# Hand-synchronised five-engine GroupNorm and self-attention block with folded weights, split-fp16 matmuls and a pipeline over four images

A Trainium2 kernel in raw Bass, reviewed for correctness before it was run.

## The reference

~~~python
import numpy as np
import jax
import jax.numpy as jnp
def _softmax(x, axis=-1):
    return jax.nn.softmax(x, axis=axis)
def _gelu(x):
    return jax.nn.gelu(x, approximate=True)
def _silu(x):
    return jax.nn.silu(x)
def _sigmoid(x):
    return jax.nn.sigmoid(x)
def _layernorm(x, axis=-1, eps=1e-05):
    m = jnp.mean(x, axis=axis, keepdims=True)
    v = jnp.var(x, axis=axis, keepdims=True)
    return (x - m) / jnp.sqrt(v + eps)
def _scatter_add(tgt, idx, src, axis=0):
    return tgt.at[idx].add(src)
def _segment_sum(src, seg, n):
    return jax.ops.segment_sum(src, seg, n)
kernel_name = 'mk_conv_seq_d1_conv_nchw256_r2_f9725c'
def setup_inputs(seed: int=0):
    np.random.seed(seed)
    _w = jnp.asarray
    def _rec_inputs():
        import jax
        import jax.numpy as jnp
        _gk = jax.random.key(seed)
        x = -0.0002928 + 1 * jax.random.normal(jax.random.fold_in(_gk, 1), (4, 128, 32, 32), jnp.float32)
        return x
    x = _rec_inputs()
    def _L0_conv_setup():
        import jax, jax.numpy as jnp
        import numpy as np
        DIM = 128
        GROUPS = 32
        EPS = 1e-06
        key = jax.random.key(seed)
        ks = jax.random.split(key, 7)
        B, C, H, W = (4, DIM, 32, 32)
        s = 1.0 / np.sqrt(C)
        return {'x': jax.random.normal(ks[0], (B, C, H, W), dtype=jnp.float32), 'gamma': jnp.ones((C,), dtype=jnp.float32), 'beta': jnp.zeros((C,), dtype=jnp.float32), 'w_qkv': jax.random.normal(ks[1], (3 * C, C), dtype=jnp.float32) * s, 'b_qkv': jnp.zeros((3 * C,), dtype=jnp.float32), 'w_proj': jax.random.normal(ks[2], (C, C), dtype=jnp.float32) * s, 'b_proj': jnp.zeros((C,), dtype=jnp.float32)}
    _L0_conv_all = _L0_conv_setup()
    _L0_conv_in = {k: v for k, v in _L0_conv_all.items() if k in ('gamma', 'beta', 'w_qkv', 'b_qkv', 'w_proj', 'b_proj')}
    del _L0_conv_all
    return {'x': x, 'L0_conv_gamma': _L0_conv_in['gamma'], 'L0_conv_beta': _L0_conv_in['beta'], 'L0_conv_w_qkv': _L0_conv_in['w_qkv'], 'L0_conv_b_qkv': _L0_conv_in['b_qkv'], 'L0_conv_w_proj': _L0_conv_in['w_proj'], 'L0_conv_b_proj': _L0_conv_in['b_proj']}
def reference(x, L0_conv_gamma, L0_conv_beta, L0_conv_w_qkv, L0_conv_b_qkv, L0_conv_w_proj, L0_conv_b_proj):
    import jax
    import jax.numpy as jnp
    def _L0_conv_ref(x, gamma, beta, w_qkv, b_qkv, w_proj, b_proj):
        import jax, jax.numpy as jnp
        import numpy as np
        DIM = 128
        GROUPS = 32
        EPS = 1e-06
        B, C, H, W = x.shape
        N = H * W
        scale = jnp.asarray(C, x.dtype) ** 0.5
        h = x.reshape(B, GROUPS, C // GROUPS, N)
        mu = h.mean(axis=(2, 3), keepdims=True)
        var = h.var(axis=(2, 3), keepdims=True)
        h = (h - mu) * jax.lax.rsqrt(var + EPS)
        h = h.reshape(B, C, N) * gamma[None, :, None] + beta[None, :, None]
        qkv = jnp.einsum('oc,bcn->bon', w_qkv, h) + b_qkv[None, :, None]
        qkv = qkv.reshape(B, 3, C, N)
        q = qkv[:, 0].transpose(0, 2, 1)
        k = qkv[:, 1].transpose(0, 2, 1)
        v = qkv[:, 2].transpose(0, 2, 1)
        attn = jnp.einsum('bqc,bkc->bqk', q, k) / scale
        attn = jax.nn.softmax(attn, axis=-1)
        out = jnp.einsum('bqk,bkc->bqc', attn, v)
        out = out.transpose(0, 2, 1)
        out = jnp.einsum('oc,bcn->bon', w_proj, out) + b_proj[None, :, None]
        return x + out.reshape(B, C, H, W)
    def _gn(v, G=32, eps=1e-05):
        B_, C_, H_, W_ = v.shape
        g = v.reshape(B_, G, C_ // G, H_, W_)
        m = jnp.mean(g, axis=(2, 3, 4), keepdims=True)
        s = jnp.var(g, axis=(2, 3, 4), keepdims=True)
        return ((g - m) / jnp.sqrt(s + eps)).reshape(v.shape)
    def _ln_c(v, eps=1e-06):
        m = jnp.mean(v, axis=1, keepdims=True)
        s = jnp.var(v, axis=1, keepdims=True)
        return (v - m) / jnp.sqrt(s + eps)
    def _ln_t(v, eps=1e-05):
        m = jnp.mean(v, axis=-1, keepdims=True)
        s = jnp.var(v, axis=-1, keepdims=True)
        return (v - m) / jnp.sqrt(s + eps)
    def _to_tokens(v):
        B_, C_, H_, W_ = v.shape
        return v.reshape(B_, C_, H_ * W_).transpose(0, 2, 1)
    def _from_tokens(t, like):
        B_, C_, H_, W_ = like.shape
        return t.transpose(0, 2, 1).reshape(B_, C_, H_, W_)
    x = _L0_conv_ref(x, L0_conv_gamma, L0_conv_beta, L0_conv_w_qkv, L0_conv_b_qkv, L0_conv_w_proj, L0_conv_b_proj)
    return x
_drawn_inputs = setup_inputs
def setup_inputs(seed=0):
    import zlib
    import numpy as np
    out = dict(_drawn_inputs(seed))
    spreads = {'L0_conv_gamma': (1.0, 0.2),
     'L0_conv_beta': (0.0, 0.1),
     'L0_conv_b_qkv': (0.0, 0.1),
     'L0_conv_b_proj': (0.0, 0.1)}
    factors = {}
    for name, (base, spread) in spreads.items():
        noise = np.random.default_rng([zlib.crc32(name.encode()), seed]).standard_normal(out[name].shape)
        drawn = base * np.exp(spread * noise) if base else spread * noise
        out[name] = jnp.asarray(drawn.astype(out[name].dtype))
    for name, factor in factors.items():
        out[name] = (out[name] * factor).astype(out[name].dtype)
    return out
~~~

## The kernel

A first version; none has passed the check yet.

The kernel computes GroupNorm, single-head attention over 1024 positions, the output projection and the residual for four images, with every semaphore written by hand. It folds the query and key weights into one matrix and the value and projection weights into another. It scales both to fp16 range and carries each operand as a high and a low fp16 part, so that the matmuls keep close to fp32 accuracy. Image b's scores and softmax overlap the tail of image b-1 and the normalisation of image b+1, with a prologue that prepares the weights and image 0.

~~~python
from contextlib import ExitStack
import math
import concourse.bass as bass
from concourse import mybir
ALU = mybir.AluOpType
ACT = mybir.ActivationFunctionType
F32 = mybir.dt.float32
F16 = mybir.dt.float16
U32 = mybir.dt.uint32
AX_X = mybir.AxisListType.X
RMAX = bass.bass_isa.ReduceOp.max
ds = bass.ds
P = 128
B = 4
N = 1024
GROUP = 4
EPS = 1e-6
HALF = 512
TILES = N // P
CT = HALF // P
CHUNKS = N // HALF
T_LAG = 2
PV_LAG = T_LAG + CT
Z_BOUND = math.sqrt(GROUP * N)
T_MAX = 2.0
C_PER_A = T_MAX * P * Z_BOUND / T_MAX
V_MAX = 4.0
W_LOADS = 8
TINY = 1e-30
LOG2_P = 10
SUM_MAX = float(N * 2 ** LOG2_P)
def attention_block(nc, x, gamma, beta, w_qkv, b_qkv, w_proj, b_proj, out):
    x_d = x.rearrange("b c h w -> b c (h w)")
    out_d = out.rearrange("b c h w -> b c (h w)")
    col = lambda v: v.rearrange("(c a) -> c a", a=1)
    esc_factor = 1.0 / (T_MAX * math.sqrt(P))
    with ExitStack() as ctx:
        def sb(name, shape, dt=F32):
            return ctx.enter_context(nc.sbuf_tensor(name, shape, dt))
        def pb(name, shape, dt=F32):
            return ctx.enter_context(nc.psum_tensor(name, shape, dt))
        def sem(name):
            return ctx.enter_context(nc.semaphore(name))
        x_sb = sb("x_sb", [P, B * N])
        wqkv_sb = sb("wqkv_sb", [P, 3, P])
        wp_sb = sb("wp_sb", [P, P])
        gamma_c = sb("gamma_c", [P, 1])
        gamma_row = sb("gamma_row", [P, P])
        beta_c = sb("beta_c", [P, 1])
        bq_c = sb("bq_c", [P, 1])
        bv_c = sb("bv_c", [P, 1])
        bp_c = sb("bp_c", [P, 1])
        ident32 = sb("ident32", [P, P])
        ident16 = sb("ident16", [P, P], F16)
        ones16 = sb("ones16", [P, P], F16)
        zero32 = sb("zero32", [P, P])
        group_avg = sb("group_avg", [P, P])
        group_sum = sb("group_sum", [P, P // GROUP])
        minus_half = sb("minus_half", [P, 1])
        wpT = sb("wpT", [P, P])
        a_raw = sb("a_raw", [P, P])
        w_raw = sb("w_raw", [P, P])
        a_mat = sb("a_mat", [P, P])
        w_mat = sb("w_mat", [P, P])
        c_raw = sb("c_raw", [P, 1])
        c_abs = sb("c_abs", [P, 1])
        ct = sb("ct", [P, 1])
        bo = sb("bo", [P, 1])
        wmax = sb("wmax", [P, 3])
        wmax_p = sb("wmax_p", [P, 2])
        wmax_all = sb("wmax_all", [P, 2])
        wmax_safe = sb("wmax_safe", [P, 2])
        winv = sb("winv", [P, 2])
        a_scaled = sb("a_scaled", [P, P])
        w_scaled = sb("w_scaled", [P, P])
        a_hi = sb("a_hi", [P, P], F16)
        a_lo = sb("a_lo", [P, P], F16)
        w_hi = sb("w_hi", [P, P], F16)
        w_lo = sb("w_lo", [P, P], F16)
        esc = sb("esc", [P, 1])
        neg_esc = sb("neg_esc", [P, 1])
        o_scale = sb("o_scale", [P, 1])
        bn = sb("bn", [P, 2, 6])
        chan_mv = sb("chan_mv", [P, 2])
        dev = sb("dev", [P, 1])
        var_in = sb("var_in", [P, 1])
        mean_g = sb("mean_g", [P, 1])
        var_eps = sb("var_eps", [P, 1])
        rstd = sb("rstd", [P, 1])
        z32 = sb("z32", [P, N])
        z_hi = sb("z_hi", [P, B * N], F16)
        z_lo = sb("z_lo", [P, B * N], F16)
        t_hi = sb("t_hi", [P, B * N], F16)
        t_lo = sb("t_lo", [P, B * N], F16)
        v_hi = sb("v_hi", [P, B * N], F16)
        v_lo = sb("v_lo", [P, B * N], F16)
        row_max = sb("row_max", [P, 2])
        exp_bias = sb("exp_bias", [P, 2])
        probs = sb("probs", [P, 2, N])
        p_hi = sb("p_hi", [P, 2, N], F16)
        p_lo = sb("p_lo", [P, 2, N], F16)
        row_sum = sb("row_sum", [P, CHUNKS, CT])
        rinv = sb("rinv", [P, CT])
        r_hi = sb("r_hi", [P, CT], F16)
        r_lo = sb("r_lo", [P, CT], F16)
        diag_hi = sb("diag_hi", [P, CT, P], F16)
        diag_lo = sb("diag_lo", [P, CT, P], F16)
        ptT = sb("ptT", [P, CHUNKS, 2, TILES, HALF], F16)
        r_sb = sb("r_sb", [P, HALF])
        attn = sb("attn", [P, HALF])
        out_sb = sb("out_sb", [P, B * N])
        scores = pb("scores", [P, 2, N])
        tr = pb("tr", [P, 2, N], F16)
        pv = pb("pv", [P, HALF])
        misc = pb("misc", [P, HALF])
        x_first = sem("x_first")
        x_rest = sem("x_rest")
        w_loaded = sem("w_loaded")
        zeroed = sem("zeroed")
        consts = sem("consts")
        const_dve = sem("const_dve")
        setup_pe = sem("setup_pe")
        setup_dve = sem("setup_dve")
        max_all = sem("max_all")
        bn_done = sem("bn_done")
        chan_ready = sem("chan_ready")
        mean_psum = sem("mean_psum")
        dev_ready = sem("dev_ready")
        var_ready = sem("var_ready")
        var_psum = sem("var_psum")
        mean_ready = sem("mean_ready")
        vareps_ready = sem("vareps_ready")
        rstd_ready = sem("rstd_ready")
        z_ready = sem("z_ready")
        zhi_ready = sem("zhi_ready")
        zlo_ready = sem("zlo_ready")
        t_psum = sem("t_psum")
        thi_ready = sem("thi_ready")
        tlo_ready = sem("tlo_ready")
        v_psum = sem("v_psum")
        vhi_ready = sem("vhi_ready")
        vlo_ready = sem("vlo_ready")
        xb_ready = sem("xb_ready")
        scores_ready = sem("scores_ready")
        max_ready = sem("max_ready")
        bias_ready = sem("bias_ready")
        exp_ready = sem("exp_ready")
        phi_ready = sem("phi_ready")
        plo_ready = sem("plo_ready")
        tr_hi = sem("tr_hi")
        tr_lo = sem("tr_lo")
        ptT_hi = sem("ptT_hi")
        ptT_lo = sem("ptT_lo")
        pv_ready = sem("pv_ready")
        rinv_ready = sem("rinv_ready")
        rhi_ready = sem("rhi_ready")
        rlo_ready = sem("rlo_ready")
        diag_ready = sem("diag_ready")
        r_psum = sem("r_psum")
        r_ready = sem("r_ready")
        attn_ready = sem("attn_ready")
        out_ready = sem("out_ready")
        stored = sem("stored")
        def wait(eng, s, value):
            if not isinstance(value, int) or value > 0:
                eng.wait_ge(s, value)
        def images(eng, body):
            body(0, prev=False, cur=True, nxt=True)
            with eng.Fori(1, B - 1) as b:
                body(b, prev=True, cur=True, nxt=True)
            body(B - 1, prev=True, cur=True, nxt=False)
            body(B, prev=True, cur=False, nxt=False)
        block = ctx.enter_context(nc.Block())
        @block.sync
        def _(sp):
            for half in range(2):
                cols = slice(half * HALF, (half + 1) * HALF)
                sp.dma_start(x_sb[:, cols], x_d[0, :, cols]).then_inc(x_first, 16)
            for b in range(1, B):
                sp.dma_start(x_sb[:, b * N:(b + 1) * N], x_d[b]).then_inc(x_rest, 16)
            for h in range(B * CHUNKS):
                b, c = divmod(h, CHUNKS)
                sp.wait_ge(out_ready, h + 1)
                sp.dma_start(out_d[b, :, c * HALF:(c + 1) * HALF],
                             out_sb[:, h * HALF:(h + 1) * HALF]).then_inc(stored, 16)
            sp.wait_ge(stored, 16 * B * CHUNKS)
        @block.gpsimd
        def _(pool):
            nc.gpsimd.memset(zero32[:], 0.0).then_inc(zeroed, 1)
            pool.wait_ge(zeroed, 1)
            nc.gpsimd.affine_select(out=ident32[:], in_=zero32[:], compare_op=ALU.not_equal, fill=1.0, base=0,
                                    pattern=[[-1, P]], channel_multiplier=1).then_inc(consts, 1)
            pool.wait_ge(setup_dve, 9)
            nc.gpsimd.partition_all_reduce(wmax_all[:], wmax_p[:], P, RMAX).then_inc(max_all, 1)
            def power(b):
                pool.wait_ge(vareps_ready, b + 1)
                nc.gpsimd.tensor_tensor(rstd[:], var_eps[:], minus_half[:], ALU.pow).then_inc(rstd_ready, 1)
            def z_low(b):
                pool.wait_ge(z_ready, b + 1)
                pool.wait_ge(zhi_ready, b + 1)
                nc.gpsimd.tensor_tensor(z_lo[:, ds(b * N, N)], z32[:], z_hi[:, ds(b * N, N)],
                                        ALU.subtract).then_inc(zlo_ready, 1)
            def p_low(b, s):
                g = b * TILES + s
                pool.wait_ge(exp_ready, g + 1)
                pool.wait_ge(phi_ready, g + 1)
                wait(pool, tr_lo, g - 1)
                nc.gpsimd.tensor_tensor(p_lo[:, s % 2], probs[:, s % 2], p_hi[:, s % 2],
                                        ALU.subtract).then_inc(plo_ready, 1)
            def residual(b, c):
                h = b * CHUNKS + c
                pool.wait_ge(attn_ready, h + 1)
                pool.wait_ge(xb_ready, b + 1)
                cols = ds(b * N + c * HALF, HALF)
                nc.gpsimd.tensor_tensor(out_sb[:, cols], attn[:], x_sb[:, cols], ALU.add).then_inc(out_ready, 1)
            power(0)
            z_low(0)
            def body(b, prev, cur, nxt):
                for s in range(TILES):
                    if cur:
                        p_low(b, s)
                    if prev and s in (2, 6):
                        residual(b - 1, s // CT)
                    if nxt and s == 3:
                        power(b + 1)
                    if nxt and s == 4:
                        z_low(b + 1)
            images(pool, body)
        @block.scalar
        def _(act):
            act.dma_start(wqkv_sb[:], w_qkv.rearrange("(t o) c -> o t c", t=3)).then_inc(w_loaded, 16)
            act.dma_start(wp_sb[:], w_proj).then_inc(w_loaded, 16)
            act.dma_start(gamma_c[:], col(gamma)).then_inc(w_loaded, 16)
            act.dma_start(beta_c[:], col(beta)).then_inc(w_loaded, 16)
            act.dma_start(bq_c[:], col(b_qkv[0:P])).then_inc(w_loaded, 16)
            act.dma_start(bv_c[:], col(b_qkv[2 * P:3 * P])).then_inc(w_loaded, 16)
            act.dma_start(bp_c[:], col(b_proj)).then_inc(w_loaded, 16)
            act.dma_start(gamma_row[:], gamma.rearrange("(a c) -> a c", a=1).broadcast_to([P, P])
                          ).then_inc(w_loaded, 16)
            def z_high(b):
                act.wait_ge(z_ready, b + 1)
                nc.scalar.activation(z_hi[:, ds(b * N, N)], z32[:], ACT.Copy).then_inc(zhi_ready, 1)
            def t_high(b, half):
                act.wait_ge(t_psum, b * 2 + half + 1)
                if half == 0:
                    act.wait_ge(setup_dve, 22)
                nc.scalar.activation(t_hi[:, ds(b * N + half * HALF, HALF)], misc[:], ACT.Identity,
                                     bias=ct[:]).then_inc(thi_ready, 1)
            def v_high(b, half):
                act.wait_ge(v_psum, b * 2 + half + 1)
                nc.scalar.activation(v_hi[:, ds(b * N + half * HALF, HALF)], misc[:], ACT.Copy
                                     ).then_inc(vhi_ready, 1)
            def exponentials(b, s):
                g = b * TILES + s
                act.wait_ge(bias_ready, g + 1)
                wait(act, plo_ready, g - 1)
                if s % CT == 0:
                    wait(act, rinv_ready, b * CHUNKS + s // CT - 1)
                nc.scalar.activation(probs[:, s % 2], scores[:, s % 2], ACT.Exp, bias=exp_bias[:, s % 2:s % 2 + 1],
                                     scale=esc[:], accum_out=row_sum[:, s // CT, s % CT:s % CT + 1]
                                     ).then_inc(exp_ready, 1)
                act.wait_ge(exp_ready, g + 1)
                wait(act, tr_hi, g - 1)
                nc.scalar.activation(p_hi[:, s % 2], probs[:, s % 2], ACT.Copy).then_inc(phi_ready, 1)
            def r_copy(b, c):
                h = b * CHUNKS + c
                act.wait_ge(r_psum, h + 1)
                wait(act, attn_ready, h)
                nc.scalar.activation(r_sb[:], misc[:], ACT.Copy).then_inc(r_ready, 1)
            z_high(0)
            t_high(0, 0)
            t_high(0, 1)
            def body(b, prev, cur, nxt):
                for s in range(TILES):
                    if cur:
                        exponentials(b, s)
                    if cur and s == 0:
                        v_high(b, 0)
                    if prev and s in (1, 5):
                        r_copy(b - 1, s // CT)
                    if cur and s == 2:
                        nc.scalar.activation(x_sb[:, ds(b * N, N)], x_sb[:, ds(b * N, N)], ACT.Identity,
                                             bias=bo[:]).then_inc(xb_ready, 1)
                    if cur and s == 4:
                        v_high(b, 1)
                    if nxt and s == 4:
                        z_high(b + 1)
                    if nxt and s in (6, 7):
                        t_high(b + 1, s - 6)
            images(act, body)
        @block.vector
        def _(dve):
            nc.vector.memset(minus_half[:], -0.5).then_inc(const_dve, 1)
            nc.vector.memset(ones16[:], 1.0).then_inc(const_dve, 1)
            dve.wait_ge(consts, 1)
            nc.vector.tensor_copy(ident16[:], ident32[:]).then_inc(const_dve, 1)
            nc.vector.tensor_reduce(group_sum[:], ident32[:].rearrange("p (g j) -> p g j", j=GROUP),
                                    AX_X, ALU.add).then_inc(const_dve, 1)
            dve.wait_ge(const_dve, 4)
            nc.vector.tensor_scalar(group_avg[:].rearrange("p (g j) -> p g j", j=GROUP),
                                    group_sum[:].unsqueeze(2).broadcast_to([P, P // GROUP, GROUP]),
                                    1.0 / GROUP, None, ALU.mult).then_inc(const_dve, 1)
            def channel_stats(b):
                if isinstance(b, int) and b == 0:
                    dve.wait_ge(x_first, 32)
                else:
                    dve.wait_ge(x_rest, 16 * (B - 1))
                for half in range(2):
                    nc.vector.bn_stats(bn[:, half, :], x_sb[:, ds(b * N + half * HALF, HALF)]).then_inc(bn_done, 1)
                dve.wait_ge(bn_done, b * 2 + 2)
                nc.vector.bn_aggr(chan_mv[:], bn[:].rearrange("p a f -> p (a f)")).then_inc(chan_ready, 1)
            def group_mean(b):
                dve.wait_ge(mean_psum, b + 1)
                dve.wait_ge(chan_ready, b + 1)
                nc.vector.tensor_tensor(dev[:], chan_mv[:, 0:1], misc[:, 0:1], ALU.subtract).then_inc(dev_ready, 1)
                dve.wait_ge(dev_ready, b + 1)
                nc.vector.scalar_tensor_tensor(out=var_in[:], in0=dev[:], scalar=dev[:], in1=chan_mv[:, 1:2],
                                               op0=ALU.mult, op1=ALU.add).then_inc(var_ready, 1)
                nc.vector.tensor_tensor(mean_g[:], chan_mv[:, 0:1], dev[:], ALU.subtract).then_inc(mean_ready, 1)
            def group_var(b):
                dve.wait_ge(var_psum, b + 1)
                nc.vector.tensor_scalar(var_eps[:], misc[:, 0:1], EPS, None, ALU.add).then_inc(vareps_ready, 1)
            def normalise(b):
                dve.wait_ge(rstd_ready, b + 1)
                dve.wait_ge(mean_ready, b + 1)
                wait(dve, zlo_ready, b)
                wait(dve, zhi_ready, b)
                nc.vector.tensor_scalar(z32[:], x_sb[:, ds(b * N, N)], mean_g[:], rstd[:], ALU.subtract, ALU.mult
                                        ).then_inc(z_ready, 1)
            def t_low(b, half):
                dve.wait_ge(thi_ready, b * 2 + half + 1)
                cols = ds(b * N + half * HALF, HALF)
                nc.vector.scalar_tensor_tensor(out=t_lo[:, cols], in0=misc[:], scalar=ct[:], in1=t_hi[:, cols],
                                               op0=ALU.add, op1=ALU.subtract).then_inc(tlo_ready, 1)
            def v_low(b, half):
                dve.wait_ge(vhi_ready, b * 2 + half + 1)
                cols = ds(b * N + half * HALF, HALF)
                nc.vector.tensor_tensor(v_lo[:, cols], misc[:], v_hi[:, cols], ALU.subtract).then_inc(vlo_ready, 1)
            def maxima(b, s):
                g = b * TILES + s
                dve.wait_ge(scores_ready, g + 1)
                nc.vector.tensor_reduce(row_max[:, s % 2:s % 2 + 1], scores[:, s % 2], AX_X, ALU.max
                                        ).then_inc(max_ready, 1)
                dve.wait_ge(max_ready, g + 1)
                wait(dve, exp_ready, g - 1)
                nc.vector.tensor_scalar(exp_bias[:, s % 2:s % 2 + 1], row_max[:, s % 2:s % 2 + 1], neg_esc[:],
                                        LOG2_P * math.log(2.0), ALU.mult, ALU.add).then_inc(bias_ready, 1)
            def take_transposes(b, i):
                g = b * TILES + i
                c, j = divmod(i, CT)
                h = b * CHUNKS + c
                if j == 0:
                    wait(dve, pv_ready, h - CHUNKS + 1)
                for part, (ready, taken) in enumerate(((tr_hi, ptT_hi), (tr_lo, ptT_lo))):
                    dve.wait_ge(ready, g + 1)
                    nc.vector.tensor_copy(
                        ptT[:, c, part, :, j * P:(j + 1) * P].bitcast(U32),
                        tr[:, part].bitcast(U32).rearrange("p (k q) -> p k q", k=TILES)).then_inc(taken, 1)
            def inverse_sums(b, c):
                h = b * CHUNKS + c
                dve.wait_ge(exp_ready, b * TILES + (c + 1) * CT)
                nc.vector.reciprocal(rinv[:], row_sum[:, c]).then_inc(rinv_ready, 1)
                dve.wait_ge(rinv_ready, h + 1)
                nc.vector.tensor_scalar(r_hi[:], rinv[:], SUM_MAX, None, ALU.mult).then_inc(rhi_ready, 1)
                dve.wait_ge(rhi_ready, h + 1)
                nc.vector.scalar_tensor_tensor(out=r_lo[:], in0=rinv[:], scalar=SUM_MAX, in1=r_hi[:],
                                               op0=ALU.mult, op1=ALU.subtract).then_inc(rlo_ready, 1)
                wait(dve, r_psum, h)
                dve.wait_ge(rlo_ready, h + 1)
                eye = ident16[:].unsqueeze(1).broadcast_to([P, CT, P])
                for diag, r in ((diag_hi, r_hi), (diag_lo, r_lo)):
                    nc.vector.tensor_tensor(diag[:], eye, r[:].unsqueeze(2).broadcast_to([P, CT, P]), ALU.mult
                                            ).then_inc(diag_ready, 1)
            def scale_output(b, c):
                h = b * CHUNKS + c
                dve.wait_ge(pv_ready, h + 1)
                dve.wait_ge(r_ready, h + 1)
                wait(dve, out_ready, h)
                nc.vector.scalar_tensor_tensor(out=attn[:], in0=pv[:], scalar=o_scale[:], in1=r_sb[:],
                                               op0=ALU.mult, op1=ALU.mult).then_inc(attn_ready, 1)
            channel_stats(0)
            group_mean(0)
            group_var(0)
            normalise(0)
            dve.wait_ge(w_loaded, 16 * W_LOADS)
            dve.wait_ge(setup_pe, 1)
            nc.vector.tensor_copy(wpT[:], scores[:, 0, 0:P]).then_inc(setup_dve, 1)
            dve.wait_ge(setup_pe, 2)
            nc.vector.tensor_copy(a_raw[:], scores[:, 0, HALF:HALF + P]).then_inc(setup_dve, 1)
            nc.vector.scalar_tensor_tensor(out=a_mat[:], in0=scores[:, 0, HALF:HALF + P], scalar=gamma_c[:],
                                           in1=gamma_row[:], op0=ALU.mult, op1=ALU.mult).then_inc(setup_dve, 1)
            dve.wait_ge(setup_pe, 3)
            nc.vector.tensor_copy(w_raw[:], scores[:, 1, 0:P]).then_inc(setup_dve, 1)
            nc.vector.tensor_scalar(w_mat[:], scores[:, 1, 0:P], gamma_c[:], None, ALU.mult).then_inc(setup_dve, 1)
            dve.wait_ge(setup_dve, 5)
            nc.vector.tensor_reduce(wmax[:, 0:1], a_mat[:], AX_X, ALU.max, apply_absolute_value=True
                                    ).then_inc(setup_dve, 1)
            nc.vector.tensor_reduce(wmax_p[:, 1:2], w_mat[:], AX_X, ALU.max, apply_absolute_value=True
                                    ).then_inc(setup_dve, 1)
            dve.wait_ge(setup_pe, 4)
            nc.vector.tensor_scalar(c_raw[:], scores[:, 1, HALF:HALF + 1], gamma_c[:], None, ALU.mult
                                    ).then_inc(setup_dve, 1)
            dve.wait_ge(setup_dve, 8)
            nc.vector.tensor_reduce(c_abs[:], c_raw[:], AX_X, ALU.max, apply_absolute_value=True
                                    ).then_inc(const_dve, 1)
            dve.wait_ge(const_dve, 6)
            nc.vector.scalar_tensor_tensor(out=wmax_p[:, 0:1], in0=c_abs[:], scalar=1.0 / C_PER_A, in1=wmax[:, 0:1],
                                           op0=ALU.mult, op1=ALU.max).then_inc(setup_dve, 1)
            dve.wait_ge(setup_pe, 5)
            nc.vector.tensor_tensor(bo[:], bp_c[:], pv[:, 0:1], ALU.add).then_inc(setup_dve, 1)
            dve.wait_ge(max_all, 1)
            nc.vector.tensor_scalar(wmax_safe[:], wmax_all[:], TINY, None, ALU.max).then_inc(setup_dve, 1)
            dve.wait_ge(setup_dve, 11)
            nc.vector.reciprocal(winv[:], wmax_safe[:]).then_inc(setup_dve, 1)
            nc.vector.tensor_scalar(esc[:], wmax_safe[:, 0:1], esc_factor, None, ALU.mult).then_inc(setup_dve, 1)
            nc.vector.tensor_scalar(neg_esc[:], wmax_safe[:, 0:1], -esc_factor, None, ALU.mult).then_inc(setup_dve, 1)
            nc.vector.tensor_scalar(o_scale[:], wmax_safe[:, 1:2], 1.0 / (V_MAX * SUM_MAX), None, ALU.mult
                                    ).then_inc(setup_dve, 1)
            dve.wait_ge(setup_dve, 15)
            nc.vector.tensor_scalar(a_scaled[:], a_mat[:], winv[:, 0:1], T_MAX, ALU.mult, ALU.mult
                                    ).then_inc(setup_dve, 1)
            nc.vector.tensor_scalar(w_scaled[:], w_mat[:], winv[:, 1:2], V_MAX, ALU.mult, ALU.mult
                                    ).then_inc(setup_dve, 1)
            nc.vector.tensor_scalar(ct[:], c_raw[:], winv[:, 0:1], T_MAX, ALU.mult, ALU.mult).then_inc(setup_dve, 1)
            dve.wait_ge(setup_dve, 18)
            nc.vector.tensor_copy(a_hi[:], a_scaled[:]).then_inc(setup_dve, 1)
            nc.vector.tensor_copy(w_hi[:], w_scaled[:]).then_inc(setup_dve, 1)
            dve.wait_ge(setup_dve, 20)
            nc.vector.tensor_tensor(a_lo[:], a_scaled[:], a_hi[:], ALU.subtract).then_inc(setup_dve, 1)
            nc.vector.tensor_tensor(w_lo[:], w_scaled[:], w_hi[:], ALU.subtract).then_inc(setup_dve, 1)
            t_low(0, 0)
            t_low(0, 1)
            def body(b, prev, cur, nxt):
                for s in range(TILES):
                    if cur:
                        maxima(b, s)
                    if prev and s < T_LAG:
                        take_transposes(b - 1, s + TILES - T_LAG)
                    if cur and s >= T_LAG:
                        take_transposes(b, s - T_LAG)
                    if prev and s in (0, 4):
                        inverse_sums(b - 1, s // CT)
                    if cur and s == 0:
                        v_low(b, 0)
                    if nxt and s == 1:
                        channel_stats(b + 1)
                    if prev and s in (1, 5):
                        scale_output(b - 1, s // CT)
                    if nxt and s == 2:
                        group_mean(b + 1)
                    if nxt and s == 3:
                        group_var(b + 1)
                        normalise(b + 1)
                    if cur and s == 4:
                        v_low(b, 1)
                    if nxt and s in (6, 7):
                        t_low(b + 1, s - 6)
            images(dve, body)
        @block.tensor
        def _(pe):
            def group_average(b, source, value, done):
                pe.wait_ge(source, b + 1)
                nc.tensor.matmul(misc[:, 0:1], group_avg[:], value, start=True, stop=True).then_inc(done, 1)
            def t_products(b, half):
                pe.wait_ge(zlo_ready, b + 1)
                if half:
                    pe.wait_ge(tlo_ready, b * 2 + 1)
                cols = ds(b * N + half * HALF, HALF)
                nc.tensor.matmul(misc[:], a_hi[:], z_hi[:, cols], start=True, stop=False)
                nc.tensor.matmul(misc[:], a_hi[:], z_lo[:, cols], start=False, stop=False)
                nc.tensor.matmul(misc[:], a_lo[:], z_hi[:, cols], start=False, stop=True).then_inc(t_psum, 1)
            def v_products(b, half):
                for k in range(CT):
                    cols = ds(b * N + (half * CT + k) * P, P)
                    dst = misc[:, k * P:(k + 1) * P]
                    nc.tensor.matmul(dst, z_hi[:, cols], w_hi[:], start=True, stop=False)
                    nc.tensor.matmul(dst, z_hi[:, cols], w_lo[:], start=False, stop=False)
                    last = nc.tensor.matmul(dst, z_lo[:, cols], w_hi[:], start=False, stop=True)
                last.then_inc(v_psum, 1)
            def score_tile(b, s):
                g = b * TILES + s
                pe.wait_ge(tlo_ready, b * 2 + s // CT + 1)
                wait(pe, exp_ready, g - 1)
                rows = ds(b * N + s * P, P)
                for half in range(2):
                    cols = ds(b * N + half * HALF, HALF)
                    dst = scores[:, s % 2, half * HALF:(half + 1) * HALF]
                    nc.tensor.matmul(dst, t_hi[:, rows], z_hi[:, cols], start=True, stop=False)
                    nc.tensor.matmul(dst, t_hi[:, rows], z_lo[:, cols], start=False, stop=False)
                    last = nc.tensor.matmul(dst, t_lo[:, rows], z_hi[:, cols], start=False, stop=True)
                last.then_inc(scores_ready, 1)
            def transposes(b, i):
                g = b * TILES + i
                for part, (src, ready, taken, done) in enumerate(((p_hi, phi_ready, ptT_hi, tr_hi),
                                                                  (p_lo, plo_ready, ptT_lo, tr_lo))):
                    pe.wait_ge(ready, g + 1)
                    wait(pe, taken, g)
                    for k in range(TILES):
                        last = nc.tensor.transpose(tr[:, part, k * P:(k + 1) * P],
                                                   src[:, i % 2, k * P:(k + 1) * P], ident16[:])
                    last.then_inc(done, 1)
            def pv_quarter(b, r):
                c, quarter = divmod(r, CT)
                h = b * CHUNKS + c
                if quarter == 0:
                    pe.wait_ge(ptT_hi, b * TILES + (c + 1) * CT)
                    pe.wait_ge(ptT_lo, b * TILES + (c + 1) * CT)
                    wait(pe, attn_ready, h)
                if c == 0 and quarter % 2 == 0:
                    pe.wait_ge(vlo_ready, b * 2 + quarter // 2 + 1)
                per = TILES // CT
                for k in range(quarter * per, (quarter + 1) * per):
                    keys = ds(b * N + k * P, P)
                    nc.tensor.matmul(pv[:], v_hi[:, keys], ptT[:, c, 0, k], start=(k == 0), stop=False)
                    nc.tensor.matmul(pv[:], v_hi[:, keys], ptT[:, c, 1, k], start=False, stop=False)
                    last = nc.tensor.matmul(pv[:], v_lo[:, keys], ptT[:, c, 0, k], start=False,
                                            stop=(k == TILES - 1))
                if quarter == CT - 1:
                    last.then_inc(pv_ready, 1)
            def spread_inverse(b, c):
                h = b * CHUNKS + c
                pe.wait_ge(diag_ready, 2 * h + 2)
                nc.tensor.matmul(misc[:], ones16[:], diag_hi[:].rearrange("p a b -> p (a b)"), start=True, stop=False)
                nc.tensor.matmul(misc[:], ones16[:], diag_lo[:].rearrange("p a b -> p (a b)"), start=False, stop=True
                                 ).then_inc(r_psum, 1)
            pe.wait_ge(consts, 1)
            pe.wait_ge(w_loaded, 16 * W_LOADS)
            nc.tensor.transpose(scores[:, 0, 0:P], wp_sb[:], ident32[:]).then_inc(setup_pe, 1)
            nc.tensor.matmul(scores[:, 0, HALF:HALF + P], wqkv_sb[:, 0], wqkv_sb[:, 1], start=True, stop=True
                             ).then_inc(setup_pe, 1)
            pe.wait_ge(setup_dve, 1)
            nc.tensor.matmul(scores[:, 1, 0:P], wqkv_sb[:, 2], wpT[:], start=True, stop=True).then_inc(setup_pe, 1)
            pe.wait_ge(const_dve, 5)
            group_average(0, chan_ready, chan_mv[:, 0:1], mean_psum)
            group_average(0, var_ready, var_in[:], var_psum)
            pe.wait_ge(setup_dve, 2)
            nc.tensor.matmul(scores[:, 1, HALF:HALF + 1], a_raw[:], beta_c[:], start=True, stop=False)
            nc.tensor.matmul(scores[:, 1, HALF:HALF + 1], wqkv_sb[:, 1], bq_c[:], start=False, stop=True
                             ).then_inc(setup_pe, 1)
            pe.wait_ge(setup_dve, 4)
            nc.tensor.matmul(pv[:, 0:1], w_raw[:], beta_c[:], start=True, stop=False)
            nc.tensor.matmul(pv[:, 0:1], wpT[:], bv_c[:], start=False, stop=True).then_inc(setup_pe, 1)
            pe.wait_ge(setup_dve, 22)
            pe.wait_ge(vareps_ready, 1)
            t_products(0, 0)
            t_products(0, 1)
            def body(b, prev, cur, nxt):
                for s in range(TILES):
                    if cur:
                        score_tile(b, s)
                    if cur and s == 0:
                        pe.wait_ge(tlo_ready, b * 2 + 2)
                        v_products(b, 0)
                    if prev and s == 1:
                        if cur:
                            pe.wait_ge(vlo_ready, b * 2 + 1)
                        spread_inverse(b - 1, 0)
                    if nxt and s == 2:
                        pe.wait_ge(vlo_ready, b * 2 + 1)
                        if prev:
                            pe.wait_ge(r_ready, b * CHUNKS - 1)
                        group_average(b + 1, chan_ready, chan_mv[:, 0:1], mean_psum)
                    if nxt and s == 3:
                        group_average(b + 1, var_ready, var_in[:], var_psum)
                    if cur and s == 4:
                        if nxt:
                            pe.wait_ge(vareps_ready, b + 2)
                        else:
                            pe.wait_ge(r_ready, b * CHUNKS - 1)
                        v_products(b, 1)
                    if prev and s == 5:
                        if cur:
                            pe.wait_ge(vlo_ready, b * 2 + 2)
                        else:
                            pe.wait_ge(r_ready, b * CHUNKS - 1)
                        spread_inverse(b - 1, 1)
                    if nxt and s == 6:
                        pe.wait_ge(vlo_ready, b * 2 + 2)
                        if prev:
                            pe.wait_ge(r_ready, b * CHUNKS)
                    if nxt and s in (6, 7):
                        t_products(b + 1, s - 6)
                    if prev and s < T_LAG:
                        transposes(b - 1, s + TILES - T_LAG)
                    if cur and s >= T_LAG:
                        transposes(b, s - T_LAG)
                    if prev and s < PV_LAG:
                        pv_quarter(b - 1, s + TILES - PV_LAG)
                    if cur and s >= PV_LAG:
                        pv_quarter(b, s - PV_LAG)
            images(pe, body)
_INS = ['x', 'L0_conv_gamma', 'L0_conv_beta', 'L0_conv_w_qkv', 'L0_conv_b_qkv', 'L0_conv_w_proj', 'L0_conv_b_proj']
_OUT = ((4, 128, 32, 32), 'float32')
def kernel(**inputs):
    import numpy as _np
    import concourse.bacc as _bacc
    from concourse import mybir as _mybir
    from concourse.bass_utils import run_bass_kernel_spmd as _run
    nc = _bacc.Bacc("TRN2", target_bir_lowering=False, num_devices=1)
    arrays, args = {}, []
    for name in _INS:
        a = _np.ascontiguousarray(inputs[name])
        arrays[f"in_{name}_dram"] = a
        args.append(nc.dram_tensor(f"in_{name}_dram", a.shape, _mybir.dt.from_np(a.dtype), kind="ExternalInput").ap())
    shape, dtype = _OUT
    out = nc.dram_tensor("out_0_dram", shape, _mybir.dt.from_np(_np.dtype(dtype)), kind="ExternalOutput").ap()
    attention_block(nc, *args, out)
    r = _run(nc, [arrays], core_ids=[0])
    return r.results[0]["out_0_dram"]
~~~

## The check

The check is the build for the chip, then a run in the instruction-level simulator with its race detector on. The run must end, and the outputs must be finite and agree with the reference within bounds. The ways it can end:

A. it passes
B. a data race: two accesses to the same memory (SBUF, PSUM or DRAM) that nothing orders, a PSUM bank conflict among them
C. a semaphore race: a wait that different increments can meet, or an increment or clear that is not ordered with a wait and can change what the wait sees
D. deadlock or hang: instructions wait on each other for ever, whether the build finds the cycle, the simulator stops, or the run times out
E. NaN or inf turns up in an output or on the way
F. wrong values: finite, but they differ from the reference by more than the check allows
G. a read of memory that was never written or still holds another tile's data, or an access out of bounds
H. the build refuses the kernel: no space, an operand or instruction that the hardware rules do not allow, or a check of the builder such as low-precision accumulation
I. the chip stops the program with an error

## The review, before the run

**Space.** SBUF comes to about 147 KB per partition; the large items are `x_sb` and `out_sb` at 16 KiB each, six 8 KiB split tensors and `ptT` at 32 KiB. PSUM is `scores` 4 banks, `tr` 2, `pv` 1 and `misc` 1, exactly the eight that the Trainium skill's PSUM page gives. About 48 semaphores are used. All fit.

**DMA counts.** `x_first` gets 2×16 and the wait is 32. `x_rest` gets 3×16 against 48, `w_loaded` 8×16 against 128, and `stored` is waited on only at its full 128. No partial count is used.

**Algebra.** `a_mat` is gamma·WqᵀWk·gamma, and `c_raw` is gamma·(Aᵀbeta + Wkᵀbq). The dropped terms are constant along a softmax row. `bo` carries the value and projection biases. The bound on `t` is 2·128·64 = 16384 plus at most 16384 from `ct`, inside fp16. `v` is bounded by 32768. Probabilities peak at 1024, so `rinv`·2^20 lies between 1 and 1024.

**Steady state.**
- `exp_bias` slots are guarded by `wait(dve, exp_ready, g - 1)`.
- `probs` is guarded by `plo_ready`, and `p_hi`/`p_lo` by `tr_hi`/`tr_lo`.
- A `scores` slot is refilled only after `exp_ready` g-1.
- `misc` passes between users through `tlo_ready`, `vlo_ready`, `r_ready` and `vareps_ready`; the counts checked for b = 1 and 2 agree.
- The in-place `x_sb` bias add follows `normalise(b)` through `bias_ready`.

**The prologue deserves the least trust.** Each engine runs its own stream in order and meets the others only at semaphores (the Trainium skill, Trainium Architecture page). VectorE and TensorE must therefore list their shared setup steps in compatible orders.

VectorE's increments of `setup_dve` number 22. The first is the `wpT` copy: `nc.vector.tensor_copy(wpT[:], scores[:, 0, 0:P]).then_inc(setup_dve, 1)`. No other engine increments that semaphore. In VectorE's stream the copy stands after `channel_stats(0)`, `group_mean(0)`, `group_var(0)` and `normalise(0)`.

`group_mean(0)` opens with `dve.wait_ge(mean_psum, b + 1)`, that is `mean_psum >= 1`. The only producer of `mean_psum` for image 0 is TensorE's `group_average(0, chan_ready, chan_mv[:, 0:1], mean_psum)`.

TensorE's stream is:
1. Wait for `consts` and `w_loaded`.
2. Transpose `wp_sb` (`setup_pe` = 1) and multiply the query and key weights (`setup_pe` = 2).
3. `pe.wait_ge(setup_dve, 1)`.
4. Multiply by `wpT` (`setup_pe` = 3).
5. `pe.wait_ge(const_dve, 5)`, then `group_average(0, ...)`.

TensorE stops at step 3 with `setup_dve` = 0. VectorE has issued five constant instructions (`const_dve` = 5), two `bn_stats` and one `bn_aggr` (`chan_ready` = 1), and stops with `mean_psum` = 0. TensorE needs the `wpT` copy, which is behind VectorE's wait; VectorE needs the mean matmul, which is behind TensorE's wait. The cycle is closed and does not depend on timing.

The rest stall behind it. GpSimd waits for `setup_dve >= 9`, ScalarE for `z_ready >= 1` and SP for `out_ready >= 1`.

**Could something else fail first?** Everything that runs before the stall is ordered. `ident32` is read after `consts`, `group_sum` is read after `const_dve >= 4`, `bn` after `bn_done >= 2`, and `x_sb` after both halves have landed. The two TensorE results go to different banks. No unwritten memory is read and nothing is written to DRAM. The remaining rival is a builder refusal, for instance of `ALU.pow` on GpSimd, of `partition_all_reduce`, or of a register-valued wait. None of these contradicts a rule in the pages.

**Chances.** A 1%, B 1%, C 1%, D 92%, E 0.5%, F 0.5%, G 0.5%, H 3%, I 0.5%.

Forecast: D

## The result

The version deadlocked.

~~~text
DeadlockException: Deadlock detected!
simulate(): machine quiescent with 14 timeline(s) still parked — deadlock:
  core 0 I-1096: parked on DeviceAcquire { device: Engine { engine: PE, component: WAIT_STAGE }, role: OTHER, parts: DeviceParts { mask: 65535, mode: 0 } }
  core 0 I-1096: parked on SemWait { wait: SyncWait { sync_type: semaphore, id: 107, ant_name: Some("setup_dve"), wait_mode: sem_ge_imm, wait_value: Some(1), wait_reg: None }, receive_overhead_ns: 29 }
  core 0 I-1098: parked on DeviceAcquire { device: Engine { engine: PE, component: WAIT_STAGE }, role: OTHER, parts: DeviceParts { mask: 65535, mode: 0 } }
  core 0 I-2418: parked on DeviceAcquire { device: Engine { engine: Pool, component: WAIT_STAGE }, role: OTHER, parts: DeviceParts { mask: 65535, mode: 0 } }
  core 0 I-284: parked on SemWait { wait: SyncWait { sync_type: semaphore, id: 118, ant_name: Some("z_ready"), wait_mode: sem_ge_imm, wait_value: Some(1), wait_reg: None }, receive_overhead_ns: 8 }
  core 0 I-286: parked on DeviceAcquire { device: Engine { engine: Activation, component: WAIT_STAGE }, role: OTHER, parts: DeviceParts { mask: 65535, mode: 0 } }
  core 0 I-579: parked on SemWait { wait: SyncWait { sync_type: semaphore, id: 111, ant_name: Some("mean_psum"), wait_mode: sem_ge_imm, wait_value: Some(1), wait_reg: None }, receive_overhead_ns: 11 }
  core 0 I-58: parked on SemWait { wait: SyncWait { sync_type: semaphore, id: 146, ant_name: Some("out_ready"), wait_mode: sem_ge_imm, wait_value: Some(1), wait_reg: None }, receive_overhead_ns: 0 }
  core 0 I-82: parked on SemWait { wait: SyncWait { sync_type: semaphore, id: 107, ant_name: Some("setup_dve"), wait_mode: sem_ge_imm, wait_value: Some(9), wait_reg: None }, receive_overhead_ns: 35 }
  core 0 I-84: parked on DeviceAcquire { device: Engine { engine: Pool, component: WAIT_STAGE }, role: OTHER, parts: DeviceParts { mask: 65535, mode: 0 } }
  core 0 I-86: parked on DeviceAcquire { device: Engine { engine: Pool, component: WAIT_STAGE }, role: OTHER, parts: DeviceParts { mask: 65535, mode: 0 } }
  Core 0: DVE waits for PE, PE waits for DVE.
  The program has branches, so an instruction said to be still to come may never run.
  Core 0: DVE is stuck at I-579 (EventSemaphore, just before kernel.py:315): mean_psum (Sem111) is 0 and must be >= 1. PE I-1099 (Matmult, kernel.py:463) would add 1, but comes 2 instructions after I-1096, where PE is stuck; 2 more instructions would add to it.
[cut]
~~~

## The repair

A later version passed the same check. Against the failing version:

~~~diff
--- before.py
+++ after.py
@@ -81,6 +81,7 @@
         neg_esc = sb("neg_esc", [P, 1])
         o_scale = sb("o_scale", [P, 1])
         bn = sb("bn", [P, 2, 6])
+        bn_seen = sb("bn_seen", [P, 2])
         chan_mv = sb("chan_mv", [P, 2])
         dev = sb("dev", [P, 1])
         var_in = sb("var_in", [P, 1])
@@ -190,8 +191,6 @@
             pool.wait_ge(zeroed, 1)
             nc.gpsimd.affine_select(out=ident32[:], in_=zero32[:], compare_op=ALU.not_equal, fill=1.0, base=0,
                                     pattern=[[-1, P]], channel_multiplier=1).then_inc(consts, 1)
-            pool.wait_ge(setup_dve, 9)
-            nc.gpsimd.partition_all_reduce(wmax_all[:], wmax_p[:], P, RMAX).then_inc(max_all, 1)
             def power(b):
                 pool.wait_ge(vareps_ready, b + 1)
                 nc.gpsimd.tensor_tensor(rstd[:], var_eps[:], minus_half[:], ALU.pow).then_inc(rstd_ready, 1)
@@ -214,6 +213,8 @@
                 cols = ds(b * N + c * HALF, HALF)
                 nc.gpsimd.tensor_tensor(out_sb[:, cols], attn[:], x_sb[:, cols], ALU.add).then_inc(out_ready, 1)
             power(0)
+            pool.wait_ge(setup_dve, 9)
+            nc.gpsimd.partition_all_reduce(wmax_all[:], wmax_p[:], P, RMAX).then_inc(max_all, 1)
             z_low(0)
             def body(b, prev, cur, nxt):
                 for s in range(TILES):
@@ -308,6 +309,7 @@
                 for half in range(2):
                     nc.vector.bn_stats(bn[:, half, :], x_sb[:, ds(b * N + half * HALF, HALF)]).then_inc(bn_done, 1)
                 dve.wait_ge(bn_done, b * 2 + 2)
+                nc.vector.tensor_copy(bn_seen[:], bn[:, :, 0])
                 nc.vector.bn_aggr(chan_mv[:], bn[:].rearrange("p a f -> p (a f)")).then_inc(chan_ready, 1)
             def group_mean(b):
                 dve.wait_ge(mean_psum, b + 1)
@@ -379,9 +381,6 @@
                 nc.vector.scalar_tensor_tensor(out=attn[:], in0=pv[:], scalar=o_scale[:], in1=r_sb[:],
                                                op0=ALU.mult, op1=ALU.mult).then_inc(attn_ready, 1)
             channel_stats(0)
-            group_mean(0)
-            group_var(0)
-            normalise(0)
             dve.wait_ge(w_loaded, 16 * W_LOADS)
             dve.wait_ge(setup_pe, 1)
             nc.vector.tensor_copy(wpT[:], scores[:, 0, 0:P]).then_inc(setup_dve, 1)
@@ -389,9 +388,11 @@
             nc.vector.tensor_copy(a_raw[:], scores[:, 0, HALF:HALF + P]).then_inc(setup_dve, 1)
             nc.vector.scalar_tensor_tensor(out=a_mat[:], in0=scores[:, 0, HALF:HALF + P], scalar=gamma_c[:],
                                            in1=gamma_row[:], op0=ALU.mult, op1=ALU.mult).then_inc(setup_dve, 1)
+            group_mean(0)
             dve.wait_ge(setup_pe, 3)
             nc.vector.tensor_copy(w_raw[:], scores[:, 1, 0:P]).then_inc(setup_dve, 1)
             nc.vector.tensor_scalar(w_mat[:], scores[:, 1, 0:P], gamma_c[:], None, ALU.mult).then_inc(setup_dve, 1)
+            group_var(0)
             dve.wait_ge(setup_dve, 5)
             nc.vector.tensor_reduce(wmax[:, 0:1], a_mat[:], AX_X, ALU.max, apply_absolute_value=True
                                     ).then_inc(setup_dve, 1)
@@ -406,6 +407,7 @@
             dve.wait_ge(const_dve, 6)
             nc.vector.scalar_tensor_tensor(out=wmax_p[:, 0:1], in0=c_abs[:], scalar=1.0 / C_PER_A, in1=wmax[:, 0:1],
                                            op0=ALU.mult, op1=ALU.max).then_inc(setup_dve, 1)
+            normalise(0)
             dve.wait_ge(setup_pe, 5)
             nc.vector.tensor_tensor(bo[:], bp_c[:], pv[:, 0:1], ALU.add).then_inc(setup_dve, 1)
             dve.wait_ge(max_all, 1)
@@ -528,10 +530,10 @@
             nc.tensor.transpose(scores[:, 0, 0:P], wp_sb[:], ident32[:]).then_inc(setup_pe, 1)
             nc.tensor.matmul(scores[:, 0, HALF:HALF + P], wqkv_sb[:, 0], wqkv_sb[:, 1], start=True, stop=True
                              ).then_inc(setup_pe, 1)
+            pe.wait_ge(const_dve, 5)
+            group_average(0, chan_ready, chan_mv[:, 0:1], mean_psum)
             pe.wait_ge(setup_dve, 1)
             nc.tensor.matmul(scores[:, 1, 0:P], wqkv_sb[:, 2], wpT[:], start=True, stop=True).then_inc(setup_pe, 1)
-            pe.wait_ge(const_dve, 5)
-            group_average(0, chan_ready, chan_mv[:, 0:1], mean_psum)
             group_average(0, var_ready, var_in[:], var_psum)
             pe.wait_ge(setup_dve, 2)
             nc.tensor.matmul(scores[:, 1, HALF:HALF + 1], a_raw[:], beta_c[:], start=True, stop=False)
~~~

## Which parts matter

Each of these was run through the same check:

- the repair without its part at lines 193 to 217 (from `pool.wait_ge(setup_dve, 9)`) of the failing version: passed the check
- the repair without its part at lines 311 to 311 (from `nc.vector.bn_aggr(chan_mv[:], bn[:].rearrange("p a f -> p (a f)")).the`) of the failing version: passed the check
- only the part of the repair at lines 84 to 84 (from `chan_mv = sb("chan_mv", [P, 2])`) of the failing version: deadlocked, as before
- only the part of the repair at lines 193 to 217 (from `pool.wait_ge(setup_dve, 9)`) of the failing version: deadlocked, as before
- only the part of the repair at lines 382 to 392 (from `group_mean(0)`) of the failing version: deadlocked, as before
- only the part of the repair at lines 395 to 395 (from `dve.wait_ge(setup_dve, 5)`) of the failing version: deadlocked, as before

## Why

**The fault.** VectorE and TensorE list the shared setup steps in incompatible orders.

VectorE's code runs `channel_stats(0)`, `group_mean(0)`, `group_var(0)`, `normalise(0)`, and only then the first setup copy, `nc.vector.tensor_copy(wpT[:], scores[:, 0, 0:P]).then_inc(setup_dve, 1)`. That copy is the first increment of `setup_dve`.

TensorE's code runs the `wp_sb` transpose, the query-key matmul, `pe.wait_ge(setup_dve, 1)`, the matmul by `wpT`, `pe.wait_ge(const_dve, 5)`, and only then `group_average(0, chan_ready, chan_mv[:, 0:1], mean_psum)`.

VectorE therefore stops in `group_mean(0)` at `dve.wait_ge(mean_psum, b + 1)`, with the `wpT` copy still ahead of it. TensorE stops at `setup_dve >= 1`, with the mean matmul still ahead of it. Each holds what the other needs.

**The message.** DVE is stuck "just before kernel.py:315" with `mean_psum` at 0, and PE is parked on `setup_dve >= 1`. The "2 more instructions" are the other two `group_average` calls with `mean_psum` in the program, in the body for image 0 and in the loop body. The parked `z_ready` and `out_ready` waits are downstream.

**A second cycle.** GpSimd's code puts `pool.wait_ge(setup_dve, 9)` before `power(0)`. VectorE's code puts `normalise(0)`, which waits for `rstd_ready` from `power(0)`, before all the `setup_dve` increments. Had the first cycle been cured with these two orders kept, this one would have closed (not run alone).

**What the repair does.** By the code, the VectorE lines carry the cure:
- `group_mean(0)` moves behind the `wpT`, `a_raw` and `a_mat` steps, so `setup_dve` reaches 3 first.
- `group_var(0)` follows `w_mat`.
- `normalise(0)` follows the ninth `setup_dve` increment, so GpSimd's wait for 9 is met before VectorE needs `rstd_ready`.

This removes the cycles; it does not hide them from the check.

**What the runs of parts decide.**
- Without the GpSimd move the repair still passes. With `normalise(0)` after the ninth increment, the old GpSimd order has no cycle.
- Without the `bn_seen` copy it still passes. That copy has nothing to do with the fault, and the `bn_seen` buffer serves only it.
- The GpSimd move alone, the buffer alone, and the part at line 395 alone all deadlock. In each, the first `group_mean(0)` is still ahead of the `wpT` copy.
- The part at lines 382 to 392 alone also deadlocks. It deletes all three calls and restores only `group_mean(0)`. By the code it passes the old cycle, but no instruction that is reached then raises `vareps_ready` to 1, which TensorE (`pe.wait_ge(vareps_ready, 1)`) and GpSimd (`power(0)`) both await. Its message is not printed.

**Not settled.** No run shown tests the complete VectorE reorder alone or the TensorE move alone. By the code, the complete VectorE reorder would remove both cycles with TensorE's old order: after the `wpT` copy TensorE reaches the mean matmul, then the variance matmul (not run). The TensorE move alone would not suffice. VectorE would pass `group_mean(0)` and stop in `group_var(0)` at `var_psum`, while the variance matmul still stands behind `setup_dve >= 1` (not run).

## On a chip

It would hang on a chip too, since each of the two waits can be met only by instructions that stand behind the other wait, whatever the timing. The Trainium skill's page Debugging Trainium Hangs lists unsatisfiable semaphore waits as a cause of kernel hangs, ending in `NRT_TIMEOUT` or status 1204. The cycle itself rests on the code and the tool message; no chip run is shown.

## The review in hindsight

The forecast and the cause were right. The step that decided it was asking where the first `setup_dve` increment stands in VectorE's stream and where the first `mean_psum` increment stands in TensorE's, then finding each behind the other's wait. The predicted stopping values (`mean_psum` = 0, `setup_dve` = 0) and the parked waits on GpSimd, ScalarE and SP match the message.

There is one omission. "The rest stall behind it" is true of this run, but the review does not say that GpSimd's wait for `setup_dve >= 9` also belongs to a cycle of its own. Reading GpSimd's order, `partition_all_reduce` before `power(0)`, against VectorE's, `normalise(0)` before every `setup_dve` increment, shows a second cycle. A reader following the review alone could move `group_mean(0)` and `group_var(0)`, leave `normalise(0)` ahead of the ninth increment, and deadlock again (not run).

## What to carry to other kernels

In a hand-synchronised prologue, write each engine's waits and increments as an ordered list. For every wait, check that its producer does not stand behind a wait whose own producer comes later in the waiter's list. After finding one cycle, trace the next waits as if it were cured: here a GpSimd wait that looked like a mere consequence was part of a second cycle. When steps are moved, check that each is put back, because a repair part that dropped `group_var(0)` and `normalise(0)` still deadlocked.
